# A change to a kernel

A Trainium2 kernel in raw Bass. Each change is traced through the code before it is run; then its result is given, and at the end why.

## The inputs

From the reference program:

~~~python
kernel_name = 'mk_dlrm_tower_d1_rec_r8_60d7e8'
~~~

The reference program's inputs, by name, type and shape:

~~~text
r_dense_features: float32 [512, 128]
ids: int32 [512, 26]
tbl_0: float32 [1000, 128]
tbl_1: float32 [125000, 128]
tbl_2: float32 [1250, 128]
tbl_3: float32 [12500, 128]
tbl_4: float32 [1000, 128]
tbl_5: float32 [1250, 128]
tbl_6: float32 [1250, 128]
tbl_7: float32 [12500, 128]
tbl_8: float32 [1000, 128]
tbl_9: float32 [1000, 128]
tbl_10: float32 [1000, 128]
tbl_11: float32 [1000, 128]
tbl_12: float32 [1250, 128]
tbl_13: float32 [1000, 128]
tbl_14: float32 [1000, 128]
tbl_15: float32 [12500, 128]
tbl_16: float32 [12500, 128]
tbl_17: float32 [1250, 128]
tbl_18: float32 [1000, 128]
tbl_19: float32 [1250, 128]
tbl_20: float32 [1250, 128]
tbl_21: float32 [12500, 128]
tbl_22: float32 [1250, 128]
tbl_23: float32 [12500, 128]
tbl_24: float32 [1000, 128]
tbl_25: float32 [1250, 128]
W_top1: float32 [607, 512]
b_top1: float32 [512]
W_top2: float32 [512, 256]
b_top2: float32 [256]
W_top3: float32 [256, 1]
~~~

## The kernel

This version passes the check below.

~~~python
from contextlib import ExitStack
import numpy as np
import concourse.bass as bass
from concourse import mybir
P = 128
BATCH = 512
D = 128
TABLES = 26
ROWS = [1000, 125000, 1250, 12500, 1000, 1250, 1250, 12500, 1000, 1000, 1000, 1000, 1250,
        1000, 1000, 12500, 12500, 1250, 1000, 1250, 1250, 12500, 1250, 12500, 1000, 1250]
FEATURES = TABLES + 1
HIDDEN1, HIDDEN2 = 512, 256
UNIT_BLOCKS1, UNIT_BLOCKS2 = HIDDEN1 // P, HIDDEN2 // P
HALF_BLOCKS1 = UNIT_BLOCKS1 // 2
SHORT = min(ROWS)
ONE_HOT = [f for f in range(TABLES) if ROWS[f] == SHORT][:9]
GATHERED = [f for f in range(TABLES) if f not in ONE_HOT]
ROW_PARTS = 125
CHUNKS = SHORT // ROW_PARTS
NQ, NG = len(ONE_HOT), len(GATHERED)
TILE = P
TILES = BATCH // TILE
SLOTS = FEATURES
FEATURE_OF_SLOT = [0] + [f + 1 for f in ONE_HOT] + [f + 1 for f in GATHERED]
SAMPLES_AT_ONCE = 4
QUADRANT = P // SAMPLES_AT_ONCE
GROUPS = TILE // SAMPLES_AT_ONCE
HALF_GROUPS = GROUPS // 2
JLOW = 3
JQ = SLOTS // JLOW
KEPT = [JLOW * (jq + 1) - 1 for jq in range(JQ)]
PAIR_AT = [sum(KEPT[:jq]) for jq in range(JQ)]
PAIR_ROWS = sum(KEPT)
GATHERS_PER_BANK = 4
GATHER_LOTS = [list(range(k, min(k + GATHERS_PER_BANK, NG))) for k in range(0, NG, GATHERS_PER_BANK)]
LOTS = len(GATHER_LOTS)
FILL_BANKS = 3
WARM_PRODUCTS = 13
RAW_RING, SPLIT_RING, ONE_HOT_RING, IDS_RING = 3, 2, 2, 3
C_IDENT, C_BASE, C_B1, C_B2, C_W3 = 0, P, P + 1, P + 5, P + 7
C_END = C_W3 + 2
def pair_rows():
    rows = np.full((PAIR_ROWS, JLOW), -1)
    for jq in range(JQ):
        for jj in range(JLOW):
            j = JLOW * jq + jj
            for i in range(j):
                a, b = sorted((FEATURE_OF_SLOT[i], FEATURE_OF_SLOT[j]))
                rows[PAIR_AT[jq] + i, jj] = D + a * (FEATURES - 1) - a * (a - 1) // 2 + b - a - 1
    return rows
def stages():
    def fills(t, lots):
        return [("gather", t, lot) for lot in lots]
    lots = range(LOTS)
    order = []
    early = fills(0, lots)
    for q in range(NQ):
        order.append(("one_hot", q))
        if q >= 1 and early:
            order.append(early.pop(0))
    order += early + fills(1, lots[:2])
    order += [("gram", 0, 0), ("gram", 0, 1), *fills(1, lots[2:]), *fills(2, lots[:2]), ("turn", 0),
              ("gram", 1, 0), ("layer1", 0, 0), ("gram", 1, 1), ("layer1", 0, 1), *fills(2, lots[2:3]),
              ("turn", 1), ("layer2", 0, 0), *fills(2, lots[3:]), ("layer2", 0, 1),
              ("gram", 2, 0), ("layer3", 0), ("layer1", 1, 0), ("gram", 2, 1), ("layer1", 1, 1), *fills(3, lots[:1]),
              ("turn", 2), ("layer2", 1, 0), *fills(3, lots[1:2]), ("layer2", 1, 1), *fills(3, lots[2:3]),
              ("layer3", 1), ("layer1", 2, 0), ("layer1", 2, 1), *fills(3, lots[3:]),
              ("gram", 3, 0), ("gram", 3, 1), ("layer2", 2, 0), ("layer2", 2, 1), ("turn", 3), ("layer3", 2),
              ("layer1", 3, 0), ("layer1", 3, 1), ("layer2", 3, 0), ("layer2", 3, 1), ("layer3", 3)]
    return order
STAGES = stages()
FILLS = [s for s in STAGES if s[0] in ("one_hot", "gather")]
def fills_with(q):
    return FILLS.index(("one_hot", q)) + 1
def copier(k):
    at = STAGES.index(FILLS[k])
    before = [s[0] for s in STAGES[:at] if s[0] in ("gram", "turn")]
    return "dve" if before and before[-1] == "turn" and k % 2 else "act"
def copies_until(engine, last):
    return sum(copier(k) == engine for k in range(last + 1))
def before_in_bank(k):
    return k - FILL_BANKS if k >= FILL_BANKS else None
def last_fill_of(tile):
    return max(k for k, f in enumerate(FILLS) if f[0] == "one_hot" or f[1] == tile)
def dlrm_tower(nc, ids_gather, ids_one_hot, dense_t, tables, w_pairs, w_dense, w2, small, out):
    f32, f32r, i32 = mybir.dt.float32, mybir.dt.float32r, mybir.dt.int32
    ALU = mybir.AluOpType
    ACT = mybir.ActivationFunctionType
    with ExitStack() as ctx:
        def sb(name, shape, dtype=f32):
            return ctx.enter_context(nc.sbuf_tensor(name, shape, dtype))
        def bank(name):
            return ctx.enter_context(nc.psum_tensor(name, [P, 512], f32))
        def sem(name):
            return ctx.enter_context(nc.semaphore(name))
        gather_ids = sb("gather_ids", [P, TILES * NG], i32)
        gathered = sb("gathered", [P, TILES, NG, D])
        spread_ids = sb("spread_ids", [P, IDS_RING, BATCH], i32)
        shifted_ids = sb("shifted_ids", [P, SPLIT_RING, BATCH])
        table_raw = sb("table_raw", [P, RAW_RING, CHUNKS, D])
        table_hi = sb("table_hi", [P, SPLIT_RING, CHUNKS, D], f32r)
        table_lo = sb("table_lo", [P, SPLIT_RING, CHUNKS, D], f32r)
        one_hot = sb("one_hot", [P, ONE_HOT_RING, CHUNKS, BATCH], f32r)
        dense = sb("dense", [P, BATCH])
        columns = sb("columns", [P, BATCH, SLOTS])
        gram = sb("gram", [P, SLOTS, QUADRANT])
        packed = sb("packed", [P, JLOW, PAIR_ROWS])
        pairs = sb("pairs", [PAIR_ROWS, JLOW, TILE])
        w_pairs_sb = sb("w_pairs_sb", [PAIR_ROWS, JLOW, HIDDEN1])
        w_dense_parts = sb("w_dense_parts", [P, 2, HIDDEN1])
        w_dense_sum = sb("w_dense_sum", [P, HIDDEN1])
        w2_sb = sb("w2_sb", [P, UNIT_BLOCKS1, HIDDEN2])
        hidden1 = sb("hidden1", [P, UNIT_BLOCKS1, TILE])
        hidden2 = sb("hidden2", [P, UNIT_BLOCKS2, TILE])
        consts = sb("consts", [P, C_END])
        warm = sb("warm", [P, BATCH], mybir.dt.bfloat16)
        warm_out = sb("warm_out", [P, 1])
        y = sb("y", [P, TILES])
        ident = consts[:, C_IDENT:C_IDENT + P]
        fill_bank = [bank(f"fill_bank{b}") for b in range(FILL_BANKS)]
        gram_banks = ctx.enter_context(nc.psum_tensor("gram_banks", [P, 2, 512], f32))
        pairs_bank = bank("pairs_bank")
        layer_bank = [bank("layer_bank0"), bank("layer_bank1")]
        gather_ids_in = sem("gather_ids_in")
        consts_in = sem("consts_in")
        dense_in = sem("dense_in")
        spread_ids_in = [sem(f"spread_ids_in{r}") for r in range(IDS_RING)]
        table_in = [sem(f"table_in{r}") for r in range(RAW_RING)]
        rows_in = [[sem(f"rows_in{t}_{lot}") for lot in range(LOTS)] for t in range(TILES)]
        w_pairs_in = sem("w_pairs_in")
        w_dense_in = sem("w_dense_in")
        w2_in = sem("w2_in")
        warm_ready = sem("warm_ready")
        shifted_ready = sem("shifted_ready")
        hi_ready = sem("hi_ready")
        lo_ready = sem("lo_ready")
        one_hot_ready = sem("one_hot_ready")
        fill_done = sem("fill_done")
        copied = {"act": sem("copied_by_act"), "dve": sem("copied_by_dve")}
        dense_slot_ready = sem("dense_slot_ready")
        gram_pads_ready = sem("gram_pads_ready")
        gram_done = sem("gram_done")
        gram_turned = sem("gram_turned")
        pairs_packed = sem("pairs_packed")
        pairs_done = sem("pairs_done")
        pairs_copied = sem("pairs_copied")
        w_dense_ready = sem("w_dense_ready")
        layer1_done = sem("layer1_done")
        hidden1_ready = [sem("hidden1_ready0"), sem("hidden1_ready1")]
        layer2_done = sem("layer2_done")
        hidden2_ready = [sem("hidden2_ready0"), sem("hidden2_ready1")]
        layer3_done = sem("layer3_done")
        y_ready = sem("y_ready")
        out_written = sem("out_written")
        block = ctx.enter_context(nc.Block())
        @block.sync
        def _(sp):
            def load_table(q):
                table = tables[ONE_HOT[q]].rearrange("(p c) d -> p (c d)", c=CHUNKS)
                even = ROW_PARTS // 16 * 16
                dst = table_raw[:, q % RAW_RING].rearrange("p c d -> p (c d)")
                if q >= RAW_RING:
                    sp.wait_ge(lo_ready, q - RAW_RING + 1)
                sp.dma_start(dst[0:even, :], table[0:even, :]).then_inc(table_in[q % RAW_RING], 16)
                sp.dma_start(dst[even:ROW_PARTS, :],
                             table[even:ROW_PARTS, :]).then_inc(table_in[q % RAW_RING], 16)
            def load_spread_ids(q):
                if q >= IDS_RING:
                    sp.wait_ge(shifted_ready, q - IDS_RING + 1)
                sp.dma_start(spread_ids[:, q % IDS_RING, :], ids_one_hot[q:q + 1, :].partition_broadcast(P)
                             ).then_inc(spread_ids_in[q % IDS_RING], 16)
            sp.dma_start(gather_ids[:], ids_gather).then_inc(gather_ids_in, 16)
            for q in range(NQ):
                load_spread_ids(q)
                if q == 0:
                    sp.dma_start(consts[:], small).then_inc(consts_in, 16)
                load_table(q)
                if q == 1:
                    sp.dma_start(dense[:], dense_t).then_inc(dense_in, 16)
                if q == 3:
                    sp.dma_start(w_dense_parts[:], w_dense).then_inc(w_dense_in, 16)
                if q == 4:
                    sp.dma_start(w_pairs_sb[:], w_pairs).then_inc(w_pairs_in, 16)
                    sp.dma_start(w2_sb[:], w2).then_inc(w2_in, 16)
            sp.wait_ge(y_ready, TILES)
            sp.dma_start(out, y[:]).then_inc(out_written, 16)
            sp.wait_ge(out_written, 16)
        @block.gpsimd
        def _(pool):
            pool.wait_ge(gather_ids_in, 16)
            for t in range(TILES):
                for lot, members in enumerate(GATHER_LOTS):
                    for k in members:
                        at = t * NG + k
                        pool.indirect_dma_start(
                            out=gathered[:, t, k, :], out_offset=None, in_=tables[GATHERED[k]],
                            in_offset=bass.IndirectOffsetOnAxis(ap=gather_ids[:, at:at + 1], axis=0),
                        ).then_inc(rows_in[t][lot], 16)
        def fill_copy(k):
            kind, *of = FILLS[k]
            if kind == "one_hot":
                return columns[:, :, 1 + of[0]], fill_bank[k % FILL_BANKS][:, :]
            t, lot = of
            members = GATHER_LOTS[lot]
            slot = 1 + NQ + members[0]
            src = fill_bank[k % FILL_BANKS][:, 0:len(members) * TILE].rearrange("p (f n) -> p n f", n=TILE)
            return columns[:, t * TILE:(t + 1) * TILE, slot:slot + len(members)], src
        @block.scalar
        def _(act):
            copy = nc.scalar.copy
            act.wait_ge(warm_ready, 1)
            nc.scalar.activation(warm_out[:], warm[:, 0:1], ACT.Identity)
            def shift(q):
                act.wait_ge(spread_ids_in[q % IDS_RING], 16 * (q // IDS_RING + 1))
                if q >= SPLIT_RING:
                    act.wait_ge(one_hot_ready, CHUNKS * (q - SPLIT_RING + 1))
                nc.scalar.activation(shifted_ids[0:ROW_PARTS, q % SPLIT_RING],
                                     spread_ids[0:ROW_PARTS, q % IDS_RING], ACT.Identity,
                                     bias=consts[0:ROW_PARTS, C_BASE:C_BASE + 1]).then_inc(shifted_ready, 1)
            def split_hi(q):
                act.wait_ge(table_in[q % RAW_RING], 32 * (q // RAW_RING + 1))
                if q >= SPLIT_RING:
                    act.wait_ge(fill_done, fills_with(q - SPLIT_RING))
                copy(table_hi[0:ROW_PARTS, q % SPLIT_RING],
                     table_raw[0:ROW_PARTS, q % RAW_RING]).then_inc(hi_ready, 1)
            act.wait_ge(consts_in, 16)
            for q in range(2):
                shift(q)
                split_hi(q)
            act.wait_ge(dense_in, 16)
            copy(columns[:, :, 0], dense[:]).then_inc(dense_slot_ready, 1)
            for stage, *of in STAGES:
                if stage in ("one_hot", "gather"):
                    k = FILLS.index((stage, *of))
                    ahead = of[0] + 2 if stage == "one_hot" and of[0] + 2 < NQ else None
                    if ahead is not None:
                        shift(ahead)
                    if copier(k) == "act":
                        act.wait_ge(fill_done, k + 1)
                        copy(*fill_copy(k)).then_inc(copied["act"], 1)
                    if ahead is not None:
                        split_hi(ahead)
                elif stage == "turn":
                    act.wait_ge(pairs_done, of[0] + 1)
                    copy(pairs[:].rearrange("c j n -> c (j n)"),
                         pairs_bank[0:PAIR_ROWS, 0:JLOW * TILE]).then_inc(pairs_copied, 1)
                elif stage == "layer1" and of[1] == 0:
                    act.wait_ge(layer1_done, 2 * of[0] + 1)
                    for m in range(HALF_BLOCKS1):
                        last = nc.scalar.activation(
                            hidden1[:, m, :], layer_bank[0][:, m * TILE:(m + 1) * TILE], ACT.Relu,
                            bias=consts[:, C_B1 + m:C_B1 + m + 1])
                    last.then_inc(hidden1_ready[0], 1)
                elif stage == "layer2" and of[1] == 0:
                    act.wait_ge(layer2_done, 2 * of[0] + 1)
                    nc.scalar.activation(hidden2[:, 0, :], layer_bank[0][:, 0:TILE], ACT.Relu,
                                         bias=consts[:, C_B2:C_B2 + 1]).then_inc(hidden2_ready[0], 1)
                elif stage == "layer3":
                    act.wait_ge(layer3_done, of[0] + 1)
                    copy(y[:, of[0]:of[0] + 1], layer_bank[1][:, 0:1]).then_inc(y_ready, 1)
        @block.vector
        def _(dve):
            copy = nc.vector.tensor_copy
            nc.vector.memset(warm[:], 0.0).then_inc(warm_ready, 1)
            nc.vector.memset(gram_banks[:], 0.0).then_inc(gram_pads_ready, 1)
            for q in range(NQ):
                dve.wait_ge(shifted_ready, q + 1)
                if q >= ONE_HOT_RING:
                    dve.wait_ge(fill_done, fills_with(q - ONE_HOT_RING))
                for c in range(CHUNKS):
                    nc.vector.tensor_scalar(
                        one_hot[0:ROW_PARTS, q % ONE_HOT_RING, c, :], shifted_ids[0:ROW_PARTS, q % SPLIT_RING],
                        float(c), None, ALU.is_equal).then_inc(one_hot_ready, 1)
                dve.wait_ge(hi_ready, q + 1)
                nc.vector.tensor_tensor(
                    table_lo[0:ROW_PARTS, q % SPLIT_RING], table_raw[0:ROW_PARTS, q % RAW_RING],
                    table_hi[0:ROW_PARTS, q % SPLIT_RING].bitcast(f32), ALU.subtract).then_inc(lo_ready, 1)
            dve.wait_ge(consts_in, 16)
            dve.wait_ge(w_dense_in, 16)
            nc.vector.tensor_tensor(w_dense_sum[:], w_dense_parts[:, 0, :], w_dense_parts[:, 1, :],
                                    ALU.add).then_inc(w_dense_ready, 1)
            for stage, *of in STAGES:
                if stage in ("one_hot", "gather"):
                    k = FILLS.index((stage, *of))
                    if copier(k) == "dve":
                        dve.wait_ge(fill_done, k + 1)
                        copy(*fill_copy(k)).then_inc(copied["dve"], 1)
                elif stage == "gram" and of[1] == 1:
                    dve.wait_ge(gram_done, 2 * of[0] + 2)
                    nc.vector.transpose(
                        gram[:], gram_banks[:, :, 0:HALF_GROUPS * SLOTS].rearrange(
                            "p h (g j) -> p j h g", j=SLOTS)).then_inc(gram_turned, 1)
                    dve.wait_ge(gram_turned, of[0] + 1)
                    for jq in range(JQ):
                        last = copy(packed[:, :, PAIR_AT[jq]:PAIR_AT[jq] + KEPT[jq]],
                                    gram[:, JLOW * jq:JLOW * (jq + 1), 0:KEPT[jq]])
                    last.then_inc(pairs_packed, 1)
                elif stage == "layer1" and of[1] == 1:
                    dve.wait_ge(layer1_done, 2 * of[0] + 2)
                    for m in range(HALF_BLOCKS1):
                        at = HALF_BLOCKS1 + m
                        last = nc.vector.tensor_scalar(
                            hidden1[:, at, :], layer_bank[1][:, m * TILE:(m + 1) * TILE],
                            consts[:, C_B1 + at:C_B1 + at + 1], 0.0, ALU.add, ALU.max)
                    last.then_inc(hidden1_ready[1], 1)
                elif stage == "layer2" and of[1] == 1:
                    dve.wait_ge(layer2_done, 2 * of[0] + 2)
                    nc.vector.tensor_scalar(hidden2[:, 1, :], layer_bank[1][:, 0:TILE],
                                            consts[:, C_B2 + 1:C_B2 + 2], 0.0, ALU.add,
                                            ALU.max).then_inc(hidden2_ready[1], 1)
        @block.tensor
        def _(pe):
            def bank_free(k):
                n = before_in_bank(k)
                if n is not None:
                    pe.wait_ge(copied[copier(n)], copies_until(copier(n), n))
            def multiply_table(k, q):
                bank_free(k)
                pe.wait_ge(hi_ready, q + 1)
                for c in range(CHUNKS):
                    pe.wait_ge(one_hot_ready, q * CHUNKS + c + 1)
                    nc.tensor.matmul(fill_bank[k % FILL_BANKS][:], table_hi[0:ROW_PARTS, q % SPLIT_RING, c, :],
                                     one_hot[0:ROW_PARTS, q % ONE_HOT_RING, c, :],
                                     start=(c == 0), stop=False)
                pe.wait_ge(lo_ready, q + 1)
                for c in range(CHUNKS):
                    last = nc.tensor.matmul(fill_bank[k % FILL_BANKS][:], table_lo[0:ROW_PARTS, q % SPLIT_RING, c, :],
                                            one_hot[0:ROW_PARTS, q % ONE_HOT_RING, c, :],
                                            start=False, stop=(c == CHUNKS - 1))
                last.then_inc(fill_done, 1)
            def turn_rows(k, t, lot):
                bank_free(k)
                members = GATHER_LOTS[lot]
                if t == 0 and lot == 0:
                    pe.wait_ge(consts_in, 16)
                pe.wait_ge(rows_in[t][lot], 16 * len(members))
                for n, f in enumerate(members):
                    last = nc.tensor.transpose(fill_bank[k % FILL_BANKS][:, n * TILE:(n + 1) * TILE],
                                               gathered[:, t, f, :], ident)
                last.then_inc(fill_done, 1)
            def dot_products(t, half):
                if t == 0 and half == 0:
                    pe.wait_ge(dense_slot_ready, 1)
                    pe.wait_ge(gram_pads_ready, 1)
                if half == 0:
                    for who in ("act", "dve"):
                        count = copies_until(who, last_fill_of(t))
                        if count:
                            pe.wait_ge(copied[who], count)
                if t and half == 0:
                    pe.wait_ge(gram_turned, t)
                for g in range(HALF_GROUPS):
                    for s in range(SAMPLES_AT_ONCE):
                        n = t * TILE + s * GROUPS + half * HALF_GROUPS + g
                        last = nc.tensor.matmul(
                            gram_banks[s * QUADRANT:s * QUADRANT + SLOTS, half, g * SLOTS:(g + 1) * SLOTS],
                            columns[:, n, :], columns[:, n, :], start=True, stop=True)
                last.then_inc(gram_done, 1)
            def turn_pairs(t):
                pe.wait_ge(pairs_packed, t + 1)
                if t:
                    pe.wait_ge(pairs_copied, t)
                for jj in range(JLOW):
                    last = nc.tensor.transpose(pairs_bank[0:PAIR_ROWS, jj * TILE:(jj + 1) * TILE],
                                               packed[:, jj, :], ident)
                last.then_inc(pairs_done, 1)
            def layer1(t, half):
                if half == 0 and t == 0:
                    pe.wait_ge(w_dense_ready, 1)
                    pe.wait_ge(w_pairs_in, 16)
                if t:
                    pe.wait_ge(hidden2_ready[half], t)
                    if half == 1:
                        pe.wait_ge(y_ready, t)
                for m in range(HALF_BLOCKS1):
                    units = slice((half * HALF_BLOCKS1 + m) * P, (half * HALF_BLOCKS1 + m + 1) * P)
                    sums = layer_bank[half][:, m * TILE:(m + 1) * TILE]
                    nc.tensor.matmul(sums, w_dense_sum[:, units], dense[:, t * TILE:(t + 1) * TILE],
                                     start=True, stop=False)
                    if half == 0 and m == 0:
                        pe.wait_ge(pairs_copied, t + 1)
                    for jj in range(JLOW):
                        last = nc.tensor.matmul(sums, w_pairs_sb[:, jj, units], pairs[:, jj, :],
                                                start=False, stop=(jj == JLOW - 1))
                last.then_inc(layer1_done, 1)
            def layer2(t, half):
                if t == 0 and half == 0:
                    pe.wait_ge(w2_in, 16)
                for k in range(UNIT_BLOCKS1):
                    if half == 0 and k % HALF_BLOCKS1 == 0:
                        pe.wait_ge(hidden1_ready[k // HALF_BLOCKS1], t + 1)
                    last = nc.tensor.matmul(layer_bank[half][:, 0:TILE],
                                            w2_sb[:, k, half * P:(half + 1) * P], hidden1[:, k, :],
                                            start=(k == 0), stop=(k == UNIT_BLOCKS1 - 1))
                last.then_inc(layer2_done, 1)
            def layer3(t):
                for half in range(2):
                    pe.wait_ge(hidden2_ready[half], t + 1)
                for k in range(UNIT_BLOCKS2):
                    last = nc.tensor.matmul(layer_bank[1][:, 0:1], hidden2[:, k, :],
                                            consts[:, C_W3 + k:C_W3 + k + 1],
                                            start=(k == 0), stop=(k == UNIT_BLOCKS2 - 1))
                last.then_inc(layer3_done, 1)
            pe.wait_ge(warm_ready, 1)
            for _ in range(WARM_PRODUCTS):
                nc.tensor.matmul(pairs_bank[:], warm[:, 0:P], warm[:], start=True, stop=True)
            for stage, *of in STAGES:
                if stage == "one_hot":
                    multiply_table(FILLS.index((stage, *of)), *of)
                elif stage == "gather":
                    turn_rows(FILLS.index((stage, *of)), *of)
                elif stage == "gram":
                    dot_products(*of)
                elif stage == "turn":
                    turn_pairs(*of)
                elif stage == "layer1":
                    layer1(*of)
                elif stage == "layer2":
                    layer2(*of)
                elif stage == "layer3":
                    layer3(*of)
def kernel(**inputs):
    import concourse.bacc as bacc
    from concourse.bass_utils import run_bass_kernel_spmd
    x = {name: np.ascontiguousarray(a) for name, a in inputs.items()}
    ids = x["ids"]
    w1 = x["W_top1"]
    padded = np.concatenate([w1, np.zeros((1, HIDDEN1), w1.dtype)])
    small = np.zeros((P, C_END), np.float32)
    small[:, C_IDENT:C_IDENT + P] = np.eye(P, dtype=np.float32)
    small[:, C_BASE] = np.arange(P) * -CHUNKS
    small[:, C_B1:C_B2] = x["b_top1"].reshape(-1, P).T
    small[:, C_B2:C_W3] = x["b_top2"].reshape(-1, P).T
    small[:, C_W3:C_END] = x["W_top3"].reshape(-1, P).T
    arrays = {
        "ids_gather": ids[:, GATHERED].reshape(TILES, TILE, NG).transpose(1, 0, 2).reshape(P, TILES * NG),
        "ids_one_hot": ids[:, ONE_HOT].T,
        "dense_t": x["r_dense_features"].T,
        "w_pairs": padded[pair_rows()],
        "w_dense": np.stack([w1[0:D], w1[-D:]], axis=1),
        "w2": x["W_top2"].reshape(UNIT_BLOCKS1, P, HIDDEN2).transpose(1, 0, 2),
        "small": small,
    }
    arrays |= {f"tbl_{f}": x[f"tbl_{f}"] for f in range(TABLES)}
    arrays = {name: np.ascontiguousarray(a) for name, a in arrays.items()}
    nc = bacc.Bacc("TRN2", target_bir_lowering=False, num_devices=1)
    d = {name: nc.dram_tensor(name, a.shape, mybir.dt.from_np(a.dtype), kind="ExternalInput").ap()
         for name, a in arrays.items()}
    out = nc.dram_tensor("out", (P, TILES), mybir.dt.float32, kind="ExternalOutput").ap()
    dlrm_tower(nc, d["ids_gather"], d["ids_one_hot"], d["dense_t"],
               [d[f"tbl_{f}"] for f in range(TABLES)], d["w_pairs"], d["w_dense"], d["w2"], d["small"], out)
    r = run_bass_kernel_spmd(nc, [arrays], core_ids=[0])
    return np.ascontiguousarray(r.results[0]["out"].T).reshape(BATCH, 1)
~~~

## The check

Each version is built for the chip and then run in the instruction-level simulator with its race detector on. The run must end, and the outputs must be finite and agree with the reference within bounds. A version can fail by a data race, a semaphore race, a deadlock, NaN or inf, wrong values, a read of memory that it has not written, or a refusal by the build. The simulator fills memory that was never written with NaN and refuses most reads of bytes that still belong to an earlier tile. The race detector takes semaphore waits and drains, with what follows from them, as order. Queue order serves between TensorE's matmuls and transposes, except in the row-tile case below; on another engine it does not order a compute instruction's write after an earlier compute instruction's read, whatever the distance. It also counts as data races, when nothing orders them, two engines on one PSUM bank and 32-partition quadrant, reads included; two matmuls from different row tiles of one tiling mode into one bank and quadrant; and two Pool instructions in which different Q7 cores both read or both write the same 16 partitions, the cores being counted from each operand's start partition. A wait on an engine's compute instruction covers its earlier compute instructions. Most reads of SBUF or PSUM bytes last written under another tensor's name are refused, padding included.

## Change 1, to the kernel above

~~~diff
--- before.py
+++ after.py
@@ -35,6 +35,7 @@
 GATHER_LOTS = [list(range(k, min(k + GATHERS_PER_BANK, NG))) for k in range(0, NG, GATHERS_PER_BANK)]
 LOTS = len(GATHER_LOTS)
 FILL_BANKS = 3
+OUTPUTS_AT = HALF_BLOCKS1 * TILE
 WARM_PRODUCTS = 13
 RAW_RING, SPLIT_RING, ONE_HOT_RING, IDS_RING = 3, 2, 2, 3
 C_IDENT, C_BASE, C_B1, C_B2, C_W3 = 0, P, P + 1, P + 5, P + 7
@@ -58,15 +59,17 @@
         order.append(("one_hot", q))
         if q >= 1 and early:
             order.append(early.pop(0))
+    def layer1(t, *blocks):
+        return [("layer1", t, m) for m in blocks]
     order += early + fills(1, lots[:2])
     order += [("gram", 0, 0), ("gram", 0, 1), *fills(1, lots[2:]), *fills(2, lots[:2]), ("turn", 0),
-              ("gram", 1, 0), ("layer1", 0, 0), ("gram", 1, 1), ("layer1", 0, 1), *fills(2, lots[2:3]),
+              ("gram", 1, 0), *layer1(0, 0, 1), ("gram", 1, 1), *layer1(0, 2, 3), *fills(2, lots[2:3]),
               ("turn", 1), ("layer2", 0, 0), *fills(2, lots[3:]), ("layer2", 0, 1),
-              ("gram", 2, 0), ("layer3", 0), ("layer1", 1, 0), ("gram", 2, 1), ("layer1", 1, 1), *fills(3, lots[:1]),
+              ("gram", 2, 0), ("layer3", 0), *layer1(1, 0, 1), ("gram", 2, 1), *layer1(1, 2, 3), *fills(3, lots[:1]),
               ("turn", 2), ("layer2", 1, 0), *fills(3, lots[1:2]), ("layer2", 1, 1), *fills(3, lots[2:3]),
-              ("layer3", 1), ("layer1", 2, 0), ("layer1", 2, 1), *fills(3, lots[3:]),
+              *layer1(2, 0, 1), ("layer3", 1), *layer1(2, 2), *fills(3, lots[3:4]), *layer1(2, 3), *fills(3, lots[4:]),
               ("gram", 3, 0), ("gram", 3, 1), ("layer2", 2, 0), ("layer2", 2, 1), ("turn", 3), ("layer3", 2),
-              ("layer1", 3, 0), ("layer1", 3, 1), ("layer2", 3, 0), ("layer2", 3, 1), ("layer3", 3)]
+              *layer1(3, 0, 1, 2, 3), ("layer2", 3, 0), ("layer2", 3, 1), ("layer3", 3)]
     return order
 STAGES = stages()
 FILLS = [s for s in STAGES if s[0] in ("one_hot", "gather")]
@@ -182,7 +185,7 @@
                 if q == 4:
                     sp.dma_start(w_pairs_sb[:], w_pairs).then_inc(w_pairs_in, 16)
                     sp.dma_start(w2_sb[:], w2).then_inc(w2_in, 16)
-            sp.wait_ge(y_ready, TILES)
+            sp.wait_ge(y_ready, 1)
             sp.dma_start(out, y[:]).then_inc(out_written, 16)
             sp.wait_ge(out_written, 16)
         @block.gpsimd
@@ -244,20 +247,17 @@
                     act.wait_ge(pairs_done, of[0] + 1)
                     copy(pairs[:].rearrange("c j n -> c (j n)"),
                          pairs_bank[0:PAIR_ROWS, 0:JLOW * TILE]).then_inc(pairs_copied, 1)
-                elif stage == "layer1" and of[1] == 0:
-                    act.wait_ge(layer1_done, 2 * of[0] + 1)
-                    for m in range(HALF_BLOCKS1):
-                        last = nc.scalar.activation(
-                            hidden1[:, m, :], layer_bank[0][:, m * TILE:(m + 1) * TILE], ACT.Relu,
-                            bias=consts[:, C_B1 + m:C_B1 + m + 1])
-                    last.then_inc(hidden1_ready[0], 1)
+                elif stage == "layer1" and of[1] < HALF_BLOCKS1:
+                    t, m = of
+                    act.wait_ge(layer1_done, UNIT_BLOCKS1 * t + m + 1)
+                    nc.scalar.activation(hidden1[:, m, :], layer_bank[0][:, m * TILE:(m + 1) * TILE], ACT.Relu,
+                                         bias=consts[:, C_B1 + m:C_B1 + m + 1]).then_inc(hidden1_ready[0], 1)
                 elif stage == "layer2" and of[1] == 0:
                     act.wait_ge(layer2_done, 2 * of[0] + 1)
                     nc.scalar.activation(hidden2[:, 0, :], layer_bank[0][:, 0:TILE], ACT.Relu,
                                          bias=consts[:, C_B2:C_B2 + 1]).then_inc(hidden2_ready[0], 1)
-                elif stage == "layer3":
-                    act.wait_ge(layer3_done, of[0] + 1)
-                    copy(y[:, of[0]:of[0] + 1], layer_bank[1][:, 0:1]).then_inc(y_ready, 1)
+            act.wait_ge(layer3_done, TILES)
+            copy(y[:], layer_bank[1][:, OUTPUTS_AT:OUTPUTS_AT + TILES]).then_inc(y_ready, 1)
         @block.vector
         def _(dve):
             copy = nc.vector.tensor_copy
@@ -295,14 +295,13 @@
                         last = copy(packed[:, :, PAIR_AT[jq]:PAIR_AT[jq] + KEPT[jq]],
                                     gram[:, JLOW * jq:JLOW * (jq + 1), 0:KEPT[jq]])
                     last.then_inc(pairs_packed, 1)
-                elif stage == "layer1" and of[1] == 1:
-                    dve.wait_ge(layer1_done, 2 * of[0] + 2)
-                    for m in range(HALF_BLOCKS1):
-                        at = HALF_BLOCKS1 + m
-                        last = nc.vector.tensor_scalar(
-                            hidden1[:, at, :], layer_bank[1][:, m * TILE:(m + 1) * TILE],
-                            consts[:, C_B1 + at:C_B1 + at + 1], 0.0, ALU.add, ALU.max)
-                    last.then_inc(hidden1_ready[1], 1)
+                elif stage == "layer1" and of[1] >= HALF_BLOCKS1:
+                    t, m = of
+                    at = m - HALF_BLOCKS1
+                    dve.wait_ge(layer1_done, UNIT_BLOCKS1 * t + m + 1)
+                    nc.vector.tensor_scalar(
+                        hidden1[:, m, :], layer_bank[1][:, at * TILE:(at + 1) * TILE],
+                        consts[:, C_B1 + m:C_B1 + m + 1], 0.0, ALU.add, ALU.max).then_inc(hidden1_ready[1], 1)
                 elif stage == "layer2" and of[1] == 1:
                     dve.wait_ge(layer2_done, 2 * of[0] + 2)
                     nc.vector.tensor_scalar(hidden2[:, 1, :], layer_bank[1][:, 0:TILE],
@@ -364,40 +363,37 @@
                     last = nc.tensor.transpose(pairs_bank[0:PAIR_ROWS, jj * TILE:(jj + 1) * TILE],
                                                packed[:, jj, :], ident)
                 last.then_inc(pairs_done, 1)
-            def layer1(t, half):
-                if half == 0 and t == 0:
+            def layer1(t, m):
+                half, at = divmod(m, HALF_BLOCKS1)
+                if m == 0 and t == 0:
                     pe.wait_ge(w_dense_ready, 1)
                     pe.wait_ge(w_pairs_in, 16)
-                if t:
+                if at == 0 and t:
                     pe.wait_ge(hidden2_ready[half], t)
-                    if half == 1:
-                        pe.wait_ge(y_ready, t)
-                for m in range(HALF_BLOCKS1):
-                    units = slice((half * HALF_BLOCKS1 + m) * P, (half * HALF_BLOCKS1 + m + 1) * P)
-                    sums = layer_bank[half][:, m * TILE:(m + 1) * TILE]
-                    nc.tensor.matmul(sums, w_dense_sum[:, units], dense[:, t * TILE:(t + 1) * TILE],
-                                     start=True, stop=False)
-                    if half == 0 and m == 0:
-                        pe.wait_ge(pairs_copied, t + 1)
-                    for jj in range(JLOW):
-                        last = nc.tensor.matmul(sums, w_pairs_sb[:, jj, units], pairs[:, jj, :],
-                                                start=False, stop=(jj == JLOW - 1))
+                units = slice(m * P, (m + 1) * P)
+                sums = layer_bank[half][:, at * TILE:(at + 1) * TILE]
+                nc.tensor.matmul(sums, w_dense_sum[:, units], dense[:, t * TILE:(t + 1) * TILE],
+                                 start=True, stop=False)
+                if m == 0:
+                    pe.wait_ge(pairs_copied, t + 1)
+                for jj in range(JLOW):
+                    last = nc.tensor.matmul(sums, w_pairs_sb[:, jj, units], pairs[:, jj, :],
+                                            start=False, stop=(jj == JLOW - 1))
                 last.then_inc(layer1_done, 1)
             def layer2(t, half):
                 if t == 0 and half == 0:
                     pe.wait_ge(w2_in, 16)
                 for k in range(UNIT_BLOCKS1):
-                    if half == 0 and k % HALF_BLOCKS1 == 0:
-                        pe.wait_ge(hidden1_ready[k // HALF_BLOCKS1], t + 1)
+                    if half == 0:
+                        pe.wait_ge(hidden1_ready[k // HALF_BLOCKS1], HALF_BLOCKS1 * t + k % HALF_BLOCKS1 + 1)
                     last = nc.tensor.matmul(layer_bank[half][:, 0:TILE],
                                             w2_sb[:, k, half * P:(half + 1) * P], hidden1[:, k, :],
                                             start=(k == 0), stop=(k == UNIT_BLOCKS1 - 1))
                 last.then_inc(layer2_done, 1)
             def layer3(t):
-                for half in range(2):
-                    pe.wait_ge(hidden2_ready[half], t + 1)
                 for k in range(UNIT_BLOCKS2):
-                    last = nc.tensor.matmul(layer_bank[1][:, 0:1], hidden2[:, k, :],
+                    pe.wait_ge(hidden2_ready[k], t + 1)
+                    last = nc.tensor.matmul(layer_bank[1][:, OUTPUTS_AT + t:OUTPUTS_AT + t + 1], hidden2[:, k, :],
                                             consts[:, C_W3 + k:C_W3 + k + 1],
                                             start=(k == 0), stop=(k == UNIT_BLOCKS2 - 1))
                 last.then_inc(layer3_done, 1)
~~~

### Trace

1. The hunks, in order.
 - `OUTPUTS_AT = HALF_BLOCKS1 * TILE` is a new constant: (4 // 2) * 128 = 256.
 - `stages()` gains a helper `layer1(t, *blocks)`. Layer 1 stages are now per unit block m in 0..3, and `("layer3", 1)` and the tile 3 fills move.
 - SP waits for `y_ready` 1 instead of `TILES`.
 - ACT handles layer 1 blocks 0 and 1 one at a time out of `layer_bank[0]`, and makes one final copy of `y` from `layer_bank[1]` columns 256 to 259.
 - DVE handles layer 1 blocks 2 and 3 one at a time out of `layer_bank[1]`.
 - PE `layer1(t, m)` writes one block and increments `layer1_done` each time. Its `y_ready` wait goes.
 - PE `layer2` waits for `hidden1_ready` per block.
 - PE `layer3` writes column `OUTPUTS_AT + t` and waits for `hidden2_ready[k]` inside its loop.

2. Stage list. NG = 26 - 9 = 17, so there are lots of 4, 4, 4, 4, 1 and LOTS = 5. For tile 3 the fills are `lots[:1]`, `lots[1:2]`, `lots[2:3]`, `lots[3:4]`, `lots[4:]`, that is 0, 1, 2, 3, 4, each once. The order inside `FILLS` is unchanged. Could `copier` change? It looks only at the last "gram" or "turn" before a fill. For the two moved fills that is still `("turn", 2)`, as before. Nothing changes in the fill banks, and all tile 3 fills precede `("gram", 3, 0)`.

3. Counts of `layer1_done`. PE adds one per block, 16 over the run. ACT waits for `UNIT_BLOCKS1 * t + m + 1`: 1 and 2 for t=0, 9 and 10 for t=2, 13 and 14 for t=3. DVE waits for 3 and 4, 11 and 12, 15 and 16. PE issues blocks 0, 1, 2, 3 in that order for each tile, so each value names one block, and the counts close.

4. Counts of `hidden1_ready`. ACT adds two per tile to `hidden1_ready[0]`, DVE two per tile to `hidden1_ready[1]`. `layer2(t, 0)` waits for `HALF_BLOCKS1 * t + k % HALF_BLOCKS1 + 1`: for t=0, 1 and 2 on each semaphore; for t=3, 7 and 8. These are reachable, and each semaphore has a single incrementing engine, so no semaphore race appears here.

5. Is `hidden1` overwritten while PE reads it? ACT's write of block 0 for tile t+1 waits for `layer1_done` at 4(t+1)+1. That increment is on a matmul behind `layer2(t, 0)` and `layer2(t, 1)` in PE's queue, and matmuls complete in program order by the Trainium skill's TensorE page. This closes.

6. Outputs in `layer_bank[1]`. `layer3(t)` writes column 256 + t with a two-matmul group. Could a later `start=True` in that bank destroy it? By the Trainium skill's PSUM page, `first_mm` clears the written bits of the whole 2 KiB bank but not its data, so a closed group's sum remains readable. Later layer 1 and layer 2 matmuls write columns 0 to 255 only. No group in the bank is left open across another: `("layer3", 1)` stands between whole layer 1 block groups. The four output columns stay intact.

7. Does `layer3` collide with DVE in bank 1? Its k=0 matmul waits only for `hidden2_ready[0]` at t+1, which comes from ACT on bank 0. The k=0 matmul then writes column 256 + t of `layer_bank[1]` before the k=1 wait on `hidden2_ready[1]`. Meanwhile DVE may be reading `layer_bank[1][:, 0:TILE]` for `hidden2[:, 1, :]`, released by `layer2_done` at 2t+2. The earlier code waited for both halves ahead of the first matmul. For t=0, `("layer3", 0)` has only `("gram", 2, 0)` between it and `("layer2", 0, 1)`. Does that stage order the DVE read? `dot_products(2, 0)` waits on `copied` for both engines, and on `gram_turned` at 2. DVE's tile 2 fill copies in the list precede its `("layer2", 0, 1)` instruction, so they cannot cover it. PE's matmul and DVE's read are thus in one bank and quadrant with nothing between them.

8. Layer 1, bank 0, first trip t=0. PE runs `layer1(0, 0)`: four matmuls into `layer_bank[0][:, 0:128]`, the last raising `layer1_done` to 1. ACT's `act.wait_ge(layer1_done, 1)` then passes and it reads `layer_bank[0][:, 0:128]` on all 128 partitions. PE's next stage is `layer1(0, 1)`, since `*layer1(0, 0, 1)` puts the two side by side. Does PE wait for ACT there? With m=1, `divmod(1, 2)` gives half=0, at=1. The `m == 0 and t == 0` test fails, `at == 0 and t` fails, and `m == 0` fails, so no wait is executed. PE writes `layer_bank[0][:, 128:256]` straight away. The columns are disjoint, yet the bank and all four quadrants are the same: [P, 512] fp32 is exactly one 2 KiB bank per partition.

9. Could another edge order ACT's read before those matmuls? PE's next wait on anything ACT does after that read comes later, at `hidden1_ready` in `layer2`. Could the matmuls of block 1 come before ACT's read? ACT waits only for `layer1_done` at 1, which covers block 0 alone. Neither direction is ordered. In the passing code ACT read only after both blocks, at `layer1_done` 2t+1, so this conflict is new. The PSUM page says that different addresses in one bank and quadrant still collide, and the check counts it as a data race.

10. Bank 1 repeats this. After `layer1(0, 2)`, DVE reads columns 0 to 127 at `layer1_done` 3, while PE in `layer1(0, 3)` (half=1, at=1) writes columns 128 to 255 with no wait. For t=2 a fill separates blocks 2 and 3, but its waits concern fill copies and gathered rows, not that DVE read. At t=3 the blocks are adjacent again.

11. A further place: `layer2(t, 0)` at k=0 waits only for `hidden1_ready[0]` at 2t+1, meaning block 0 has been read. Its matmul writes bank 0 while ACT may still be reading block 1 there. The wait for 2t+2 comes only at k=1.

12. Remaining places. The final ACT copy waits for `layer3_done` 4, behind every PE write, and `layer1(3, ...)` and `layer2(3, 1)` reads by DVE are covered through `hidden2_ready[1]`, which the last `layer3` awaits. Its source is [128, 4] fp32 at columns 256 to 259, written by all four `layer3` calls, and `y` is [P, 4]. SP waits for the single `y_ready`. Nothing is unwritten or illegal there, and no wait is unreachable, since ACT, DVE and PE walk the same `STAGES`.

13. Weighing. Indices, counts and values close. The deciding fault is splitting each two-block layer 1 half into separate releases while both blocks share one PSUM bank: ACT reads `layer_bank[0]` for block 0 with nothing ordering it against PE's block 1 matmuls. It lies on the first trip and is unordered whatever the timing. The same fault in bank 1, the early `layer2` write and the early `layer3` write follow. The forecast is a data race by PSUM bank conflict.

Verdict before the run: it fails with a data race (chance of passing: 3 in 100).

### Result

The version failed with a data race.

~~~text
PsumBankConflict: PSUM bank conflict (core 0): Activation READ(layer_bank0) and the earlier PE WRITE(layer_bank0) both use PSUM bank 6, partitions 0-31, and nothing orders them: the earlier instruction is PE instruction #399 and engine Activation is only synchronized with PE instructions through #398.
Prior Instruction I-1172 :  PE Matmult out=[dt.float32@layer_bank0_set+128:[[512, 128], [1, 128]]] in=[dt.float32@dense_set:[[512, 128], [1, 128]], dt.float32@w_dense_sum_set+128:[[512, 128], [1, 128]]] start_tensor_calc=True stop_tensor_calc=False tile_size=(128, 128) tile_position=(0, 0) 
Current Instruction I-409 : ACT Activation wait:S[layer1_done]>=1 out=[dt.float32@hidden1_set:[[512, 128], [1, 128]]] in=[dt.float32@layer_bank0_set:[[512, 128], [1, 128]], dt.float32@consts_set+129:[[137, 128], [1, 1]], 1, 0] func=ActivationFunctionType.Relu  update:S[hidden1_ready0]++1
~~~

## Trying a fix

Steps 8 and 9 found it: I-1172 (PE #399) is block 1's opening matmul at `layer_bank0` column 128; I-409, released by `layer1_done` 1, is synchronized only through #398. PE needs `hidden1_ready` before each second block; steps 7, 10 and 11 name the sibling places, mended too.

~~~diff
--- before.py
+++ after.py
@@ -371,4 +371,6 @@
                 if at == 0 and t:
                     pe.wait_ge(hidden2_ready[half], t)
+                if at:
+                    pe.wait_ge(hidden1_ready[half], HALF_BLOCKS1 * t + at)
                 units = slice(m * P, (m + 1) * P)
                 sums = layer_bank[half][:, at * TILE:(at + 1) * TILE]
@@ -384,4 +386,6 @@
                 if t == 0 and half == 0:
                     pe.wait_ge(w2_in, 16)
+                if half == 0:
+                    pe.wait_ge(hidden1_ready[0], HALF_BLOCKS1 * (t + 1))
                 for k in range(UNIT_BLOCKS1):
                     if half == 0:
@@ -392,6 +396,7 @@
                 last.then_inc(layer2_done, 1)
             def layer3(t):
+                for half in range(2):
+                    pe.wait_ge(hidden2_ready[half], t + 1)
                 for k in range(UNIT_BLOCKS2):
-                    pe.wait_ge(hidden2_ready[k], t + 1)
                     last = nc.tensor.matmul(layer_bank[1][:, OUTPUTS_AT + t:OUTPUTS_AT + t + 1], hidden2[:, k, :],
                                             consts[:, C_W3 + k:C_W3 + k + 1],
~~~

Each second block now starts after the first was read, `layer2(t, 0)` after both bank 0 reads, and `layer3` after the DVE read in bank 1. The counts 2t+1 and 2t+2 are reachable, because the awaited reads depend only on stages earlier in `STAGES`, so no cycle of waits forms. The single output copy and per-block releases stay. The remaining risk is a hidden conflict around the output columns in bank 1, which looks small. Chance of passing: 93 in 100.

The patched version passed the check.

The run bears out the repair: the reported conflict is gone and the whole check passes, though the patched version was not run on a chip. The three hunks ran only together, so none is proven alone. The patch cures the fault. It gives up PE's overlap with the first block's read, and the early first matmul in `layer2(t, 0)` and `layer3`. At t = 2 the added `layer2` wait orders nothing new.

## Why change 1 failed

The rule is the PSUM page's, and the check states it too: two engines on one bank and quadrant at the same time collide whatever the address, and the check counts it where nothing orders the two. A [P, 512] fp32 tensor is one bank, so disjoint columns share it. Before the change each half had one increment, raised after both blocks.

A run on a chip could go wrong too (not tried): where the accesses coincide, the PSUM page reports `PSUM_COLLISION`, status 1004 and mostly wrong data for the colliding reader.

The trace in hindsight. The forecast was right. Steps 8 and 9 decided it. Step 11 is too broad: at t = 2 `dot_products(3, 0)` stands before `layer2(2, 0)` and waits for ACT's copy of the last tile 3 fill (k = 28, even, so `copier` gives "act"), which ACT makes after reading block 1, so that read is ordered there; the fault holds at t = 0, 1 and 3. Step 2 leaves out that `copier` also tests `k % 2`, which changes nothing because the order in `FILLS` is the same. The counts recheck: 9 and 10, 11 and 12, 13 to 16 for `layer1_done`, 7 and 8 for `hidden1_ready`.

The message does not reach the faults of steps 7, 10 and 11; the code supports them, step 11 except at t = 2. The patched version has none of them: the wait under `if at:` answers steps 8 and 9 in bank 0 and step 10 in bank 1, `HALF_BLOCKS1 * (t + 1)` answers step 11, and the two `hidden2_ready` waits ahead of the `layer3` matmuls answer step 7.

To carry over. When a release is split so that a reader starts after one block of a PSUM bank, check whether PE writes the next block into the same bank and quadrant with nothing to order that write against the read; disjoint columns do not separate them.
